# A change to a kernel

A Trainium2 kernel in raw Bass. Each change is traced through the code before it is run; then its result is given, and at the end why.

## The inputs

The reference program's inputs, by name, type and shape:

~~~text
L0_attn_a_hidden_states: float32 [8, 1024, 256]
L0_attn_a_mu_x: float32 [256]
L0_attn_a_W_x1: float32 [160, 256]
L0_attn_a_W_x2: float32 [256, 160]
L0_attn_a_x_bias: float32 [5, 256]
L0_attn_a_W_r: float32 [128, 256]
L0_attn_a_W_k: float32 [128, 256]
L0_attn_a_W_v: float32 [256, 256]
L0_attn_a_W_g: float32 [256, 256]
L0_attn_a_A_w: float32 [64, 256]
L0_attn_a_B_w: float32 [128, 64]
L0_attn_a_b_w: float32 [128]
L0_attn_a_bonus: float32 [4, 32]
L0_attn_a_gn_weight: float32 [256]
L0_attn_a_gn_bias: float32 [256]
L0_attn_a_W_o: float32 [256, 256]
L0_attn_b_Wqkv: float32 [256, 768]
L0_attn_b_bqkv: float32 [768]
L0_attn_b_Wout: float32 [256, 256]
L0_attn_b_bout: float32 [256]
L0_ffn_fast_b: float32 [16, 16]
L0_ffn_w_fc: float32 [1024, 256]
L0_ffn_w_proj: float32 [256, 1024]
L0_ffn_u: float32 [1024, 16]
L0_ffn_v: float32 [16, 256]
L0_ffn_gate: float32 []
~~~

## The kernel

This version passes the check below. Parts that the changes do not touch are left out, as marked.

~~~python
import math
from contextlib import ExitStack
import numpy as np
from concourse import mybir
F32 = mybir.dt.float32
BF16 = mybir.dt.bfloat16
F32R = mybir.dt.float32r
I32 = mybir.dt.int32
ALU = mybir.AluOpType
ACT = mybir.ActivationFunctionType
AX = mybir.AxisListType
P = 128
BATCH, SEQ, DIM = 8, 1024, 256
KT = DIM // P
TOKENS = BATCH * SEQ
BANK = 512
CHUNK = BANK
CT = CHUNK // P
CHUNKS = TOKENS // CHUNK
EPS = 1e-5
HEADS_A, KD, VD, LOWRANK, GATERANK, MIXES = 4, 128, 256, 32, 64, 5
# ... lines 22 to 28 left out
HIDDEN, RANK = 1024, 16
HT = HIDDEN // P
HEADS, HD, GROUP = 16, 16, 4
GROUPS = HEADS // GROUP
QB = SEQ // P
HALVES = SEQ // BANK
MAIN = 3 * HD
BIASROWS = 2 * QB - 2
SHIFTROW = MAIN + BIASROWS
STACK = SHIFTROW + 2
ROWGROUPS = P // STACK
def slopes():
    start = 2 ** (-2 ** (-(math.log2(HEADS) - 3)))
    mantissa, exponent = np.frexp(np.asarray([start ** i for i in range(HEADS)], dtype=np.float32))
    return [(2 * float(m), 2.0 ** (int(e) - 1)) for m, e in zip(mantissa, exponent)]
def constants():
    c = {"c_ident": np.eye(P, dtype=np.float32)}
    s, t = np.arange(P)[:, None] % BLOCK, np.arange(BLOCK)[None, :]
    parts = [(s == t) | (s // 2 == t // 2) & (s % 2 == 0) & (t % 2 == 1)]
    for level in range(1, NEARBY):
        m = 1 << level
        parts.append(((s // (2 * m) == t // (2 * m)) & (s // m % 2 == 0))[:, t[0] // m % 2 == 1])
    c["c_mask"] = np.concatenate(parts, 1).astype(np.float32)
    q, power = np.arange(SEQ), np.asarray([power for _, power in slopes()])[:, None, None]
    picked = (q[None, :] // P == np.arange(QB)[:, None]).astype(np.float32)
    i, j = np.arange(QB)[:, None], q[None, :] // P
    sign, near = np.where(i == j, np.where(i < CT, -1, 1), np.sign(i - j)), np.arange(P)
    c["c_qrows"] = np.concatenate([(picked * (q % P))[1:QB - 1], picked])
    c["c_krows"] = np.ones((STACK - SHIFTROW, SEQ))
    c["c_kbias"] = np.concatenate([-power * sign[1:QB - 1], power * (sign * (q % P) - P * np.abs(i - j))], 1)
    short = np.minimum(0, 2 * (near[None, :] - near[:, None]))
    short = np.stack([short, short.T]).reshape(2, P // STACK, STACK, P)
# ... lines 61 to 66 stand in the diff
    c = {k: v.astype(np.float32) for k, v in c.items()}
    return {k: np.ascontiguousarray(v) for k, v in c.items()}
class Ring:
    def __init__(self, places, free):
        self.places, self.free, self.taken, self.at = places, [free] * len(places), 0, {}
    def take(self, name, used_up):
        i = self.taken % len(self.places)
        self.taken += 1
        self.at[name] = self.places[i]
        before, self.free[i] = self.free[i], used_up
        return self.places[i], before
def side_by_side(*parts):
    running = [[steps * weight, part, 0] for steps, part, weight in parts]
    while running:
        part = min(running, key=lambda r: (r[2] + 0.5) / r[0])
        if next(part[1], running) is running:
            running.remove(part)
        part[2] += 1
def spread(ap, n):
    return ap.unsqueeze(len(ap.shape)).to_broadcast(list(ap.shape) + [n])
def token_tiles(dram):
    return dram.rearrange("b (t p) c -> p (b t) c", p=P)
def words(ap):
    return ap.bitcast(F32)
def tiled(ap):
    return ap.rearrange("(k p) n -> p k n", p=P)
def column(ap):
    return ap.rearrange("(p a) -> p a", a=1)
def recurrent_mixer(nc, banks, x_in, x_out, d):
    with nc.cleanup_on_exit(), ExitStack() as ctx:
        sb = lambda n, s, dt=F32: ctx.enter_context(nc.sbuf_tensor("a_" + n, s, dt))
        sem = lambda n: nc.alloc_semaphore("a_" + n)
# ... lines 99 to 125 left out
        offset = np.cumsum([0] + [CHUNK >> l for l in range(TREE + 1)]).tolist()
# ... lines 127 to 130 left out
        pair = [sb(f"pair{i}", [P, HEADS_A, P]) for i in range(2)]
# ... lines 132 to 137 left out
        rstd, half = sb("rstd", [P, CT * HEADS_A]), sb("half", [P, CT * HEADS_A])
# ... lines 139 to 186 left out
        def tensor(pe):
# ... lines 188 to 293 left out
            def output(c, i):
                tok, t = i * P, CT * c + i
                fresh, weights = t % QB == 0, pair[t % 2]
# ... lines 297 to 358 left out
        def scalar(act):
# ... lines 360 to 424 left out
            def pair_products(c, i):
                t = CT * c + i
                weights, near = pair[t % 2], masked[t % 2]
# ... lines 428 to 438 left out
                for at in range(0, P, BLOCK):
                    rows = slice(at, at + BLOCK)
                    last = act.activation(weights[rows, :, rows], near[rows, :, :], ACT.Copy)
# ... lines 442 to 489 left out
        def vector(dve):
# ... lines 491 to 502 left out
            def normalize(c):
# ... lines 504 to 506 left out
                for i in range(CT):
                    dve.tensor_scalar(xn[i][:, :], xs[c % X_BUFS][:, i, :], mean_var[:, i, 0:1], norm_rstd[:, i:i + 1],
                                      ALU.subtract, ALU.mult).then_inc(xn_made, 1)
# ... lines 510 to 517 left out
            def first_mix(c):
# ... lines 519 to 521 left out
                for kt in range(KT):
                    last = dve.scalar_tensor_tensor(out=mixed_x[:, kt, :], in0=deltas[c % 2][:, kt, :], scalar=mu_x[:, kt:kt + 1],
                                                    in1=xn_t[c % 2][:, kt, 1:], op0=ALU.mult, op1=ALU.add)
                last.then_inc(mixed_x_made, 1)
            def mix_in(c, first):
# ... lines 527 to 529 left out
                for i in (first, first + 1):
# ... lines 531 to 535 left out
                    dve.scalar_tensor_tensor(out=mix(j)[:, kt, :], in0=ring.at["mu", c, j, kt], scalar=x_bias[:, n, kt:kt + 1],
                                             in1=deltas[c % 2][:, kt, :], op0=ALU.add, op1=ALU.mult).then_inc(mu_scaled, 1)
# ... lines 538 to 541 left out
            def gates(c, m):
                out = gate[c % 3][:, m, :]
                dve.wait_ge(g_tanh, 2 * c + m + 1)
                dve.scalar_tensor_tensor(out=out, in0=out, scalar=1.0, in1=ring.at["g", c, m],
                                         op0=ALU.add, op1=ALU.mult).then_inc(gated, 1)
            def level(c, l):
# ... lines 548 to 559 left out
                dve.tensor_tensor(blocks(qs[l + 1][:, :])[:, :, 1, :], blocks(qs[l][:, :])[:, :, 1, :],
                                  spread(tot[:, :, 0], 1 << l), ALU.mult)
                dve.tensor_tensor(tots[l + 1], tot[:, :, 0], tot[:, :, 1], ALU.mult).then_inc(tree_dve, 1)
            def pair_products(c, i):
                t = CT * c + i
                near = masked[t % 2]
# ... lines 566 to 569 left out
                dve.tensor_tensor(near[:, :, :], products[:, :, 0:BLOCK],
                                  mask[:, 0:BLOCK].unsqueeze(1).to_broadcast([P, HEADS_A, BLOCK]), ALU.mult).then_inc(masked_made, 1)
                dve.wait_ge(masked_made, t + 1)
                for l in range(1, NEARBY):
# ... lines 574 to 577 left out
                    dve.copy_predicated(upper(near[:, :, :], l), picked, moved).then_inc(levels_added, 1)
            def carry_over(c, i):
# ... lines 580 to 587 left out
                else:
                    dve.scalar_tensor_tensor(out=then[:, :], in0=now[:, :], scalar=totals[c % 2][TREE][:, i:i + 1],
                                             in1=kv[:, 0:HV], op0=ALU.mult, op1=ALU.add).then_inc(state_made, 1)
            groups = lambda ap: ap.rearrange("p t (h n) -> p (t h) n", n=HV)
            def power(c):
                dve.wait_ge(o_squared, c + 1)
                dve.tensor_reduce(rstd[:, :], groups(o_sq), axis=AX.X, op=ALU.add).then_inc(o_power, 1)
            def scale(c):
                o = o_bufs[c % 2]
                dve.wait_ge(o_rstd, c + 1)
                dve.tensor_tensor(groups(o[:, :, :]), groups(o[:, :, :]), spread(rstd[:, :], HV), ALU.mult).then_inc(o_scaled, 1)
# ... lines 599 to 602 left out
            def get_ready():
# ... lines 604 to 606 left out
                dve.tensor_scalar(gn_w[:, :], gn_w[:, :], 0.5, None, ALU.mult)
                dve.tensor_scalar(gn_b[:, :], gn_b[:, :], 0.5, None, ALU.mult)
                dve.wait_ge(summed, 1)
                dve.tensor_scalar(v_mean[:, :], v_mean[:, :], 1.0 / HV, None, ALU.mult).then_inc(summed, 1)
# ... lines 611 to 619 left out
            for c in TURNS:
# ... lines 621 to 629 left out
                on(c - 1, power)
# ... lines 631 to 653 left out
        def gpsimd(pool):
# ... lines 655 to 675 left out
            def level(c, l):
# ... lines 677 to 690 left out
                if l == TREE // 2:
                    for own in (qs[0][:, 0::2], ks[0][:, 1::2]):
                        pool.tensor_scalar(own, own, bonus[:, 0:1], 1.0, ALU.mult, ALU.mult)
                pool.tensor_tensor(blocks(ks[l + 1][:, :])[:, :, 0, :], blocks(ks[l][:, :])[:, :, 0, :],
                                   spread(tot[:, :, 1], 1 << l), ALU.mult).then_inc(tree_pool, 1)
            def carry_over(c, i):
# ... lines 697 to 700 left out
                pool.tensor_tensor(spread_state[(t + 1) % 2][:, :, :], state[(t + 1) % 2][:, :].unsqueeze(1).to_broadcast([P, HEADS_A, HV]),
                                   spread(by_head[:, :], HV), ALU.mult).then_inc(state_spread, 1)
            def root_out(c):
                pool.wait_ge(o_power, c + 1)
                pool.tensor_scalar(rstd[:, :], rstd[:, :], 1.0 / HV, EPS, ALU.mult, ALU.add).then_inc(o_eps, 1)
                pool.wait_ge(o_eps, c + 1)
                pool.tensor_tensor(rstd[:, :], rstd[:, :], half[:, :], ALU.pow).then_inc(o_rstd, 1)
            def gate_out(c):
                pool.wait_ge(o_t_made, 2 * c + 2)
                pool.wait_ge(gated, 2 * c + 2)
                pool.tensor_tensor(o_t[:, :, :], o_t[:, :, :], gate[c % 3][:, :, :], ALU.mult).then_inc(o_gated, 1)
            for s in pair:
# ... lines 713 to 780 left out
def feed_forward(nc, banks, x_in, x_out, d, tag, prepared):
    with nc.cleanup_on_exit(), ExitStack() as ctx:
        sb = lambda n, s, dt=F32: ctx.enter_context(nc.sbuf_tensor(f"{tag}_{n}", s, dt))
        sem = lambda n: nc.alloc_semaphore(f"{tag}_{n}")
# ... lines 785 to 848 left out
        def tensor(pe):
# ... lines 850 to 886 left out
            def normalize(c):
                x_hi, x_lo = x_hi_bufs[c % 2], x_lo_bufs[c % 2]
                yield from steps(3)
                for kt in range(KT):
                    b = normal[(3 * c + kt) % 2]
                    chunk, part = divmod(3 * c + kt - 2, 3)
# ... lines 893 to 997 left out
        def vector(dve):
            def prepare_weights():
# ... lines 1000 to 1002 left out
                def find_scales(w, rows, cols, scale, first_row, base):
# ... lines 1004 to 1007 left out
                    dve.tensor_scalar(scale[:, 0:rows], scale[:, 0:rows], 1.0 / (cols * P), 1e-5, ALU.mult, ALU.max).then_inc(scales, 1)
                    dve.wait_ge(scales, base + 2)
                    dve.tensor_scalar(upper[:, these], scale[:, 0:rows], 0.5, None, ALU.mult)
                    dve.tensor_scalar(lower[:, these], scale[:, 0:rows], -0.5, None, ALU.mult).then_inc(scales, 1)
# ... lines 1012 to 1029 left out
                dve.tensor_scalar(gate_fc[:, :], gate_fc[:, :], gate[:, 0:1], None, ALU.mult).then_inc(u_steps, 1)
                dve.wait_ge(u_steps, 2)
                dve.tensor_tensor(u[:, :, :], u[:, :, :], spread(gate_fc[:, :], RANK), ALU.mult).then_inc(u_steps, 1)
# ... lines 1033 to 1051 left out
                for kt in range(KT):
                    dve.tensor_scalar(diagonal[:, kt, :], ident[:, :], scale_proj[:, kt:kt + 1], None, ALU.mult).then_inc(diagonal_made, 1)
# ... lines 1054 to 1066 left out
            def normalize(c):
# ... lines 1068 to 1074 left out
                for i in range(CT):
                    dve.tensor_scalar(xn[i][:, :], x[:, i, :], mean_var[:, i, 0:1], norm_rstd[:, i:i + 1],
                                      ALU.subtract, ALU.mult).then_inc(xn_made, 1)
# ... lines 1078 to 1107 left out
            def down(c):
                for i in range(CT):
# ... lines 1110 to 1114 left out
                    dve.tensor_tensor(scaled_out[use % 2][:, :], back[use % 3][:, 0:DIM], scale_row[:, :], ALU.mult).then_inc(y_scaled, 1)
# ... lines 1116 to 1188 left out
                sp.wait_ge(row_made, KT)
                for name, t in kept.items():
                    prepared[name] = nc.dram_tensor(f"ffn_{name}", t.shape, t.dtype, kind="Internal").ap()
                    sp.dma_start(words(prepared[name]), words(t[:])).then_inc(kept_moved, 16)
            else:
                for name, t in kept.items():
                    sp.dma_start(words(t[:]), words(prepared[name])).then_inc(kept_moved, 16)
                for c in range(1, X_BUFS - 1):
                    load(c)
            for c in range(CHUNKS):
                load(c + X_BUFS - 1)
                store(c)
            for i in range(X_BUFS):
                sp.wait_ge(x_out_sem[i], 16 * len(range(i, CHUNKS, X_BUFS)))
            sp.wait_ge(kept_moved, 16 * len(kept))
        with nc.Block() as block:
            block.tensor(tensor)
            block.scalar(scalar)
            block.vector(vector)
            block.gpsimd(gpsimd)
            block.sync(sync)
def attention(nc, banks, x_in, x_out, d):
    with nc.cleanup_on_exit(), ExitStack() as ctx:
        sb = lambda n, s, dt=F32: ctx.enter_context(nc.sbuf_tensor("b_" + n, s, dt))
        sem = lambda n: nc.alloc_semaphore("b_" + n)
        GW = GROUP * HD
        VW = HD + 1
        SLOT = P // GROUP
        SETS, X_BUFS = 3, 2
        ALL = BATCH * GROUPS
        PAIRS = GROUP // ROWGROUPS
# ... lines 1220 to 1225 stand in the diff
        w_out = [sb(f"w_out_{part}", [P, KT, DIM], F32R) for part in ("hi", "lo")]
        b_qk, scale_qk = sb("b_qk", [P, GROUPS]), sb("scale_qk", [P, 1])
        b_scaled = sb("b_scaled", [P, GROUPS])
        b_v, b_v_wide, b_out = sb("b_v", [P, KT]), sb("b_v_wide", [P, KT, P]), sb("b_out", [P, DIM])
        q_stack = sb("q_stack", [P, SETS * PAIRS, SEQ], F32R)
        k_stack = sb("k_stack", [P, SETS * PAIRS, SEQ], F32R)
        stats, mean_var = sb("stats", [P, QB, 6]), sb("mean_var", [P, QB, 2])
        norm_rstd, minus_half = sb("norm_rstd", [P, QB]), sb("minus_half", [P, QB])
        minus_mean = sb("minus_mean", [P, QB])
        xs = [sb(f"x{i}", [P, QB, DIM]) for i in range(X_BUFS)]
        xn = [sb(f"xn{i}", [P, DIM]) for i in range(2)]
        x_his = [sb(f"x_hi{i}", [P, KT, SEQ], F32R) for i in range(2)]
        x_los = [sb(f"x_lo{i}", [P, KT, SEQ], F32R) for i in range(2)]
        qk = sb("qk", [P, SEQ])
        qk_hi, qk_lo = sb("qk_hi", [P, SEQ], F32R), sb("qk_lo", [P, SEQ], F32R)
        vs = [sb(f"v{i}", [P, QB, HEADS, VW]) for i in range(2)]
        half_max = sb("half_max", [P, GROUP * QB, HALVES])
        row_max = sb("row_max", [P, 2, GROUP * QB])
        shift, shift_full = sb("shift", [2 * GROUP * QB, P], F32R), sb("shift_full", [2 * GROUP * QB, P])
        P_BUFS = 6
        p_t = [sb(f"p_t{i}", [P, 2, BANK]) for i in range(P_BUFS)]
        pv = sb("pv", [P, BANK])
        recip = sb("recip", [P, CT * GROUP])
        att = sb("att", [P, QB, DIM])
        att_hi, att_lo = ([sb(f"att_{part}{i}", [P, KT, P], F32R) for i in range(2)] for part in ("hi", "lo"))
        raw_qk, raw_v, raw_out = p_t[0], p_t[1][:, :, 0:DIM], p_t[2][:, :, 0:DIM]
        y = [sb(f"y{i}", [P, DIM]) for i in range(2)]
        shift_dram = [nc.dram_tensor(f"b_shift_dram{i}", (2, GROUP, SEQ), F32R, kind="Internal").ap() for i in range(2)]
        k_bias = nc.dram_tensor("b_k_bias", (HEADS, BIASROWS, SEQ), F32R, kind="Internal").ap()
        scores, values = [banks[:, 0:2, :], banks[:, 2:4, :]], banks[:, 4, :]
        x_in_sem, x_out_sem = [sem(f"x_in{i}") for i in range(X_BUFS)], [sem(f"x_out{i}") for i in range(X_BUFS)]
        ident_in, qk_weights_in, v_weights_in, out_weights_in = sem("ident_in"), sem("qk_weights_in"), sem("v_weights_in"), sem("out_weights_in")
        bias_cast, tables_cast, scaled = sem("bias_cast"), sem("tables_cast"), sem("scaled")
        half_set, cleared, widened = sem("half_set"), sem("cleared"), sem("widened")
        weights_hi, weights_split = sem("weights_hi"), sem("weights_split")
        bias_ready, bias_made = sem("bias_ready"), sem("bias_made")
        stacked = [sem(f"stacked{i}") for i in range(SETS * GROUP)]
        shift_out, shift_in = sem("shift_out"), [sem(f"shift_in{i}") for i in range(2)]
        stats_made, moments = sem("stats_made"), sem("moments")
        eps_added, norm_scale = sem("eps_added"), sem("norm_scale")
        xn_made, first_xn_made = sem("xn_made"), sem("first_xn_made")
# ... lines 1267 to 1272 stand in the diff
        col_scores, p_made, weighed = sem("col_scores"), sem("p_made"), sem("weighed")
        pv_made, pv_turned, recip_made, att_made = sem("pv_made"), sem("pv_turned"), sem("recip_made"), sem("att_made")
        att_turned, att_hi_made, att_lo_made = sem("att_turned"), sem("att_hi_made"), sem("att_lo_made")
        y_ready, y_made, y_added, x_biased = sem("y_ready"), sem("y_made"), sem("y_added"), sem("x_biased")
        QK_WEIGHTS, OUT_WEIGHTS, TABLES = GROUPS + 2, KT + 2, 2 * ROWGROUPS + 2
        misc = Ring([banks[:, i, :] for i in (5, 6, 7)], (cleared, 1))
        STEPS, STACKS, VALUES, NORMALIZE = GROUP * HALVES * QB, 2, QB, 1 + QB
        LEAD, TURN = 16, 2
        def schedule(attend, maxima, stacks, make_values, normalize, row_parts=1):
            rows = maxima()
            def lead():
                for _ in range(STEPS + LEAD):
                    for _ in range(row_parts):
                        next(rows)
                    yield
            for g in range(1 - GROUPS, ALL):
                b, last = (g - 1) // GROUPS + 1, g % GROUPS == GROUPS - 1
                side_by_side(*([(STEPS, attend(g, rows), 1)] if g >= 0 else []),
                             *([(STEPS + LEAD, lead(), 1)] if g == -1 else []),
                             *([(STACKS, stacks(g + 2), 3)] if 0 <= g + 2 < ALL else []),
                             *([(VALUES, make_values(b), 1)] if last and b < BATCH else []),
                             *([(NORMALIZE, normalize(b), 1)] if g % GROUPS == 1 and b < BATCH else []))
        def row_turns():
            for n in range(ALL * STEPS + 2 * TURN):
# ... lines 1297 to 1302 stand in the diff
                    for pair in range(PAIRS):
                        for rg in range(ROWGROUPS):
                            yield (g * HALVES + half) * QB + kb, half, kb, pair, rg
        def tails(weigh, conclude):
            waiting = []
            def values_of(t, part):
                if t >= 0:
                    use, kb = divmod(t, QB)
                    weigh(t, use, kb, part)
                    if kb == QB - 1 and part:
                        waiting.append(conclude(use // HALVES, use % HALVES))
            def step():
                if waiting and next(waiting[0], waiting) is waiting:
                    waiting.pop(0)
            def follow(t, pair):
                if pair == 0:
                    if (t - 2) % QB == 0:
                        values_of(t - 2, 0)
                        values_of(t - 2, 1)
                        step()
                    else:
                        values_of(t - 2, 1)
                elif (t - 1) % QB:
                    values_of(t - 1, 0)
                    step()
            def finish():
                end = ALL * HALVES * QB
                values_of(end - 2, 1)
                values_of(end - 1, 0)
                values_of(end - 1, 1)
                while waiting:
                    step()
# ... lines 1335 to 1338 left out
        slot_of = lambda g: g % SETS * GROUP
        def place(g, i):
            return i // PAIRS * STACK, g % SETS * PAIRS + i % PAIRS
        def stack_head(queue, g, i):
# ... lines 1343 to 1348 left out
            queue.dma_start(words(k_stack[first + MAIN:first + SHIFTROW, slot, :]),
                            words(k_bias[g % GROUPS * GROUP + i])).then_inc(stacked[s], 16)
        def tensor(pe):
            def add_block_bias(out, g, pair, rg, variant):
                rows = slice(rg * STACK, (rg + 1) * STACK)
                for part in range(PARTS):
                    cols = slice(part * STACK, (part + 1) * STACK)
                    last = pe.matmul(out[:, cols], tables[rows, g % GROUPS * PAIRS + pair, 1 - variant, part, :], unit[rows, :],
                                     start=False, stop=part == PARTS - 1, tile_position=(rg * STACK, 0))
# ... lines 1358 to 1398 left out
            def make_stacks(g):
                b, hg = divmod(g, GROUPS)
# ... lines 1401 to 1404 left out
                for half in range(HALVES):
                    cols = slice(half * BANK, (half + 1) * BANK)
                    m, (used, n) = misc.take(("qk", g, half), (qk_made, 2 * g + half + 1))
                    pe.wait_ge(used, n)
                    in_three(m, lambda part, kt: w_qk[part][:, kt, hg * 2 * GW:(hg + 1) * 2 * GW], lambda part, kt: x[part][:, kt, cols], qk_ready)
                    yield
            def find_maxima():
                pe.wait_ge(tables_cast, 16 * TABLES)
                for g, turn, pair, qb, half, rg in row_turns():
                    if g and turn == TURN:
                        m, (used, n) = misc.take(("turn", g - 1), (shift_copied, g))
                        pe.wait_ge(used, n)
                        pe.wait_ge(row_max_made, g)
                        pe.transpose(m[0:2 * GROUP * QB, 0:P], row_max[:, :, :].rearrange("p a n -> p (a n)"),
                                     ident[:, :]).then_inc(max_turned, 1)
                    if g < ALL:
                        first, slot = place(g, pair + rg * PAIRS)
                        rows, here, at = slice(first, first + SHIFTROW), qb // CT == half, qb % CT * P
                        m, (used, n) = misc.take(("max", g, turn), (half_max_made, STEPS * g + turn + 1))
                        if turn % (STEPS // PAIRS) < ROWGROUPS:
                            pe.wait_ge(stacked[slot_of(g) + pair + rg * PAIRS], 112 * (g // SETS + 1))
                        pe.wait_ge(used, n)
                        last = pe.matmul(m, q_stack[rows, slot, qb * P:(qb + 1) * P], k_stack[rows, slot, half * BANK:(half + 1) * BANK],
                                         start=True, stop=not here, tile_position=(first, 0))
                        if not here:
                            last.then_inc(row_scores, 1)
                        yield
                        if here:
                            add_block_bias(m[:, at:at + P], g, pair, rg, int(qb >= CT)).then_inc(row_scores, 1)
                        yield
            def weigh(t, use, kb, part):
                b, hg = divmod(use // HALVES, GROUPS)
# ... lines 1437 to 1443 stand in the diff
                                     tile_position=(0, i * SLOT))
                last.then_inc(weighed, 1)
            def conclude(g, half):
                b, hg = divmod(g, GROUPS)
                use = HALVES * g + half
                m, (used, n) = misc.take(("pv", g, half), (att_made, use + 1))
                pe.wait_ge(used, n)
                pe.wait_ge(pv_made, use + 1)
                for i in range(CT):
                    last = pe.transpose(m[:, i * P:(i + 1) * P], pv[:, i * P:(i + 1) * P], ident[:, :])
                last.then_inc(pv_turned, 1)
                yield
                if (hg, half) != (GROUPS - 1, HALVES - 1):
                    return
                pe.wait_ge(att_made, use + 1)
                for i in range(QB + 1):
                    if i < QB:
                        m, (used, n) = misc.take(("att", b, i), (att_lo_made, QB * b + i + 1))
                        pe.wait_ge(used, n)
                        for kt in range(KT):
                            last = pe.transpose(m[:, kt * P:(kt + 1) * P], att[:, i, kt * P:(kt + 1) * P], ident[:, :])
                        last.then_inc(att_turned, 1)
                        if i == 0:
                            continue
                    turned, tile = (att_hi[(i - 1) % 2], att_lo[(i - 1) % 2]), QB * b + i
                    m, (used, n) = misc.take(("y", b, i - 1), (y_made, tile))
                    pe.wait_ge(used, n)
                    pe.wait_ge(att_lo_made, tile)
                    if tile == 1:
                        pe.wait_ge(weights_split, 3)
                    in_three(m[:, 0:DIM], lambda part, kt: turned[part][:, kt, :], lambda part, kt: w_out[part][:, kt, :], y_ready)
                    yield
            def attend(g, rows):
                b = g // GROUPS
                pe.wait_ge(shift_in[g % 2], 16 * ROWGROUPS * (g // 2 + 1))
                pe.wait_ge(v_made, QB * (b + 1))
# ... lines 1480 to 1486 stand in the diff
                                     start=True, stop=not here, tile_position=(first, 0))
                    if not here:
                        last.then_inc(col_scores, 1)
                    next(rows, None)
                    if here:
                        add_block_bias(out[:, at:at + P], g, pair, rg, int(kb < CT)).then_inc(col_scores, 1)
                    next(rows, None)
                    if rg == ROWGROUPS - 1:
                        follow(t, pair)
                    yield
            follow, finish_tails = tails(weigh, conclude)
            pe.wait_ge(ident_in, 16)
            pe.wait_ge(cleared, 1)
            schedule(attend, find_maxima, make_stacks, make_values, normalize, row_parts=2)
            finish_tails()
        def scalar(act):
            def normalize(b):
                x_hi = x_his[b % 2]
                yield
                for i in range(0, QB, 2):
                    yield
                    act.wait_ge(xn_turned, 4 * b + i // 2 + 1)
                    if b >= 2:
                        act.wait_ge(qk_ready, 2 * GROUPS * (b - 1))
                        act.wait_ge(v_ready, QB * (b - 1))
                    act.activation(x_hi[:, :, i * P:(i + 2) * P], misc.at["xn", b, i].rearrange("p (k n) -> p k n", k=KT),
                                   ACT.Copy).then_inc(x_hi_made, 1)
                    yield
            def make_values(b):
                v = vs[b % 2]
                for i in range(QB):
                    act.wait_ge(v_ready, QB * b + i + 1)
                    if b >= 2:
                        act.wait_ge(weighed, 2 * HALVES * QB * GROUPS * (b - 1))
                    act.activation(v[:, i, :, 0:HD], by_head(misc.at["v", b, i][:, 0:DIM]), ACT.Copy).then_inc(v_made, 1)
                    yield
            def make_stacks(g):
                hg = g % GROUPS
                for half in range(HALVES):
# ... lines 1526 to 1530 left out
                    if g:
                        for i in range(GROUP):
# ... lines 1533 to 1538 left out
                    if use == 1:
# ... lines 1540 to 1542 left out
                        for i in range(PAIRS, GROUP):
                            stack_head(act, 0, i)
                    yield
            def find_maxima():
                for g, turn, *_ in row_turns():
                    if g and turn == TURN + 1:
                        m = misc.at["turn", g - 1][0:2 * GROUP * QB, 0:P]
# ... lines 1550 to 1554 left out
            def weigh(t, use, kb, part):
                if kb == QB - 1 and part:
# ... lines 1557 to 1560 left out
            def conclude(g, half):
                b, hg = divmod(g, GROUPS)
                yield
                if (hg, half) != (GROUPS - 1, HALVES - 1):
# ... lines 1565 to 1581 left out
            def attend(g, rows):
                for t, half, kb, pair, rg in turns(g):
                    if rg == ROWGROUPS - 1:
                        use = 2 * t + pair
                        act.wait_ge(col_scores, ROWGROUPS * (use + 1))
                        if use >= P_BUFS:
# ... lines 1588 to 1590 left out
                        act.activation(p_t[use % P_BUFS][:, :, :], scores[use % 2], ACT.Exp, scale=slopes()[pair][0]).then_inc(p_made, 1)
                    next(rows, None)
                    if rg == ROWGROUPS - 1:
                        follow(t, pair)
# ... lines 1595 to 1600 left out
        def vector(dve):
# ... lines 1602 to 1606 left out
            def normalize(b):
# ... lines 1608 to 1618 left out
                if b == 0:
                    dve.wait_ge(qk_weights_in, 16 * QK_WEIGHTS)
                    dve.tensor_scalar(b_scaled[:, :], b_qk[:, :], scale_qk[:, 0:1], None, ALU.mult).then_inc(scaled, 1)
                    split(0, raw_qk, w_qk)
                yield
                for i in range(0, QB, 2):
                    if b == 0:
# ... lines 1626 to 1628 left out
                        dve.tensor_scalar(xn[1][:, :], x[:, i + 1, :], minus_mean[:, i + 1:i + 2], norm_rstd[:, i + 1:i + 2],
                                          ALU.add, ALU.mult).then_inc(first_xn_made, 1)
                    yield
                    here = slice(i * P, (i + 2) * P)
                    dve.wait_ge(x_hi_made, 4 * b + i // 2 + 1)
                    if b >= 2:
                        dve.wait_ge(qk_ready, 2 * GROUPS * (b - 1))
                        dve.wait_ge(v_ready, QB * (b - 1))
                    dve.tensor_tensor(x_los[b % 2][:, :, here], misc.at["xn", b, i].rearrange("p (k n) -> p k n", k=KT),
                                      x_his[b % 2][:, :, here].bitcast(F32), ALU.subtract).then_inc(x_lo_made, 1)
# ... lines 1639 to 1654 left out
            def find_maxima():
                for g, turn, pair, qb, half, rg in row_turns():
                    if g and turn == 0:
# ... lines 1658 to 1660 left out
                        both = lambda i: half_max[:, :, i].unsqueeze(1).to_broadcast([P, 2, GROUP * QB])
                        dve.tensor_tensor(row_max[:, :, :], both(0), both(1), ALU.min).then_inc(row_max_made, 1)
                    if g < ALL:
# ... lines 1664 to 1666 left out
                        dve.tensor_reduce(half_max[:, (pair + rg * PAIRS) * QB + qb, half:half + 1], misc.at["max", g, turn],
                                          axis=AX.X, op=ALU.max, negate=True).then_inc(half_max_made, 1)
                    yield
            def weigh(t, use, kb, part):
                pass
            def conclude(g, half):
                b, hg = divmod(g, GROUPS)
                use = HALVES * g + half
                slots = misc.at["pv", g, half].rearrange("p (t h n) -> p t h n", t=CT, h=GROUP)
# ... lines 1676 to 1683 left out
                dve.tensor_tensor(att[:, half * CT:(half + 1) * CT, hg * GW:(hg + 1) * GW].rearrange("p t (h n) -> p t h n", n=HD),
                                  slots[:, :, :, 0:HD], spread(by_tile, HD), ALU.mult).then_inc(att_made, 1)
                yield
                if (hg, half) != (GROUPS - 1, HALVES - 1):
# ... lines 1688 to 1699 left out
            def attend(g, rows):
                for t, half, kb, pair, rg in turns(g):
                    next(rows, None)
                    if rg == ROWGROUPS - 1:
                        follow(t, pair)
# ... lines 1705 to 1713 left out
        def gpsimd(pool):
            def normalize(b):
# ... lines 1716 to 1722 left out
                pool.tensor_scalar(minus_mean[:, :], mean_var[:, :, 0], -1.0, None, ALU.mult)
# ... lines 1724 to 1727 left out
                for i in range(0, QB, 2):
# ... lines 1729 to 1731 left out
                    for j in range(2 if b else 1):
                        pool.tensor_scalar(xn[j][:, :], x[:, i + j, :], minus_mean[:, i + j:i + j + 1], norm_rstd[:, i + j:i + j + 1],
                                           ALU.add, ALU.mult).then_inc(xn_made, 1)
# ... lines 1735 to 1739 left out
                    if (b, i) == (0, QB - 2):
                        pool.dma_start(unit[:, :], d["c_unit"]).then_inc(tables_cast, 16)
# ... lines 1742 to 1752 left out
            def make_stacks(g):
                for half in range(HALVES):
                    use, cols = 2 * g + half, slice(half * BANK, (half + 1) * BANK)
                    pool.wait_ge(qk_hi_made, use + 1)
                    pool.wait_ge(qk_made, use + 1)
                    if g:
                        for i in range(GROUP):
                            pool.wait_ge(stacked[slot_of(g - 1) + i], 112 * ((g - 1) // SETS + 1))
                    pool.tensor_tensor(qk_lo[:, cols], qk[:, cols], qk_hi[:, cols].bitcast(F32), ALU.subtract).then_inc(qk_lo_made, 1)
                    yield
            def find_maxima():
                lo = slice(0, GROUP * QB)
                for g, turn, *_ in row_turns():
                    if g and turn == TURN + 1:
                        pool.wait_ge(shift_copied, g)
                        if g >= 2:
                            pool.wait_ge(shift_out, 16 * (g - 1))
                        pool.tensor_copy(shift[:, :], shift_full[:, :]).then_inc(shift_hi, 1)
                        pool.wait_ge(shift_hi, g)
                        pool.tensor_tensor(shift[lo, :], shift_full[lo, :], shift[lo, :].bitcast(F32), ALU.subtract).then_inc(shift_made, 1)
                    yield
            def weigh(t, use, kb, part):
                pass
            def conclude(g, half):
                b, hg = divmod(g, GROUPS)
                yield
                if (hg, half) != (GROUPS - 1, HALVES - 1):
                    return
                for i in range(QB):
                    x, tile = xs[b % X_BUFS][:, i, :], QB * b + i
                    pool.wait_ge(y_made, tile + 1)
                    pool.wait_ge(x_biased, tile + 1)
                    pool.tensor_tensor(x, x, y[tile % 2][:, :], ALU.add).then_inc(y_added, 1)
# ... lines 1786 to 1791 stand in the diff
                    yield
            follow, finish_tails = tails(weigh, conclude)
            pool.memset(minus_half[:, :], -0.5).then_inc(half_set, 1)
            every_slot = lambda ap: ap.unsqueeze(1).to_broadcast([ap.shape[0], SETS * PAIRS, SEQ])
            pool.wait_ge(x_in_sem[0], 16)
            pool.dma_start(k_bias, d["c_kbias"]).then_inc(bias_cast, 16)
            for first in range(0, P, STACK):
                pool.dma_start(q_stack[first + MAIN:first + SHIFTROW, :, :], every_slot(d["c_qrows"])).then_inc(tables_cast, 16)
                pool.dma_start(k_stack[first + SHIFTROW:first + STACK, :, :], every_slot(d["c_krows"])).then_inc(tables_cast, 16)
            pool.wait_ge(half_set, 1)
            schedule(attend, find_maxima, make_stacks, make_values, normalize)
            finish_tails()
        def sync(sp):
            def load(b):
                if b < BATCH:
                    i = b % X_BUFS
                    if b >= X_BUFS:
                        sp.wait_ge(x_out_sem[i], 16 * (b // X_BUFS))
                    sp.dma_start(xs[i][:, :, :], token_tiles(x_in)[:, b * QB:(b + 1) * QB, :]).then_inc(x_in_sem[i], 16)
            def normalize(b):
                for _ in range(NORMALIZE):
                    yield
            def make_values(b):
                for _ in range(VALUES):
                    yield
            def make_stacks(g):
                yield
                yield
                sp.wait_ge(bias_cast, 16)
                sp.wait_ge(qk_hi_made, 2 * (g + 1))
                sp.wait_ge(qk_lo_made, 2 * (g + 1))
                if g >= SETS:
                    sp.wait_ge(col_scores, STEPS * (g - SETS + 1))
                for i in range(GROUP):
                    if g or i < PAIRS:
                        stack_head(sp, g, i)
            def find_maxima():
                for after, turn, *_ in row_turns():
                    if after and turn == TURN + 1:
                        g = after - 1
                        slots = slice(g % SETS * PAIRS, (g % SETS + 1) * PAIRS)
                        sp.wait_ge(shift_made, g + 1)
                        if g >= 2:
                            sp.wait_ge(shift_in[g % 2], 16 * ROWGROUPS * (g // 2))
                        sp.dma_start(words(shift_dram[g % 2].rearrange("a h (b n) -> (a h b) n", n=P)), words(shift[:, :])).then_inc(shift_out, 16)
                        sp.wait_ge(shift_out, 16 * (g + 1))
                        for rg in range(ROWGROUPS):
                            rows = slice(rg * STACK + SHIFTROW, (rg + 1) * STACK)
                            sp.dma_start(words(q_stack[rows, slots, :]),
                                         words(shift_dram[g % 2][:, rg * PAIRS:(rg + 1) * PAIRS, :])).then_inc(shift_in[g % 2], 16)
                    yield
            def weigh(t, use, kb, part):
                pass
            def conclude(g, half):
                b, hg = divmod(g, GROUPS)
                yield
                if (hg, half) != (GROUPS - 1, HALVES - 1):
                    return
                for i in range(QB):
                    yield
                    if b == BATCH - 1 and i % 2:
                        sp.wait_ge(y_added, QB * b + i + 1)
                        sp.dma_start(token_tiles(x_out)[:, QB * b + i - 1:QB * b + i + 1, :], xs[b % X_BUFS][:, i - 1:i + 1, :]).then_inc(x_out_sem[b % X_BUFS], 16)
                if b == BATCH - 1:
                    return
# ... lines 1857 to 1867 stand in the diff
            load(0)
            sp.dma_start(raw_qk[:, :, :], tiled(d["Wqkv"][:, 0:2 * DIM])).then_inc(qk_weights_in, 16)
            sp.dma_start(scale_qk[:, :], d["c_qkscale"]).then_inc(qk_weights_in, 16)
            for g in range(GROUPS):
                sp.dma_start(b_qk[:, g:g + 1], column(d["bqkv"][g * P:(g + 1) * P])).then_inc(qk_weights_in, 16)
            sp.dma_start(raw_v, tiled(d["Wqkv"][:, 2 * DIM:3 * DIM])).then_inc(v_weights_in, 16)
            sp.dma_start(raw_out, tiled(d["Wout"])).then_inc(out_weights_in, 16)
            for kt in range(KT):
                sp.dma_start(b_v[:, kt:kt + 1], column(d["bqkv"][2 * DIM + kt * P:2 * DIM + (kt + 1) * P])).then_inc(out_weights_in, 16)
            sp.dma_start(b_out[:, :], d["bout"].partition_broadcast(P)).then_inc(out_weights_in, 16)
            load(1)
            schedule(attend, find_maxima, make_stacks, make_values, normalize)
            finish_tails()
            for i in range(X_BUFS):
                stores = BATCH // X_BUFS + (QB // 2 - 1 if i == (BATCH - 1) % X_BUFS else 0)
                sp.wait_ge(x_out_sem[i], 16 * stores)
        with nc.Block() as block:
            block.tensor(tensor)
            block.scalar(scalar)
            block.vector(vector)
            block.gpsimd(gpsimd)
            block.sync(sync)
def build(nc, d, out):
    with ExitStack() as ctx:
        banks = ctx.enter_context(nc.psum_tensor("banks", [P, 8, BANK], F32))
        between = [nc.dram_tensor(f"x{i}", (BATCH, SEQ, DIM), F32, kind="Internal").ap() for i in range(3)]
        recurrent_mixer(nc, banks, d["hidden_states"], between[0], d)
        prepared = {}
        feed_forward(nc, banks, between[0], between[1], d, "ffn1", prepared)
        attention(nc, banks, between[1], between[2], d)
        feed_forward(nc, banks, between[2], out, d, "ffn2", prepared)
# ... lines 1899 to 1901 left out
def lay_out(name, a):
    a = np.asarray(a)
    if name in GROUPED:
        qk = a[..., 0:2 * DIM].reshape(a.shape[:-1] + (2, GROUPS, DIM // GROUPS))
        a = np.concatenate([np.swapaxes(qk, -3, -2).reshape(a.shape[:-1] + (2 * DIM,)), a[..., 2 * DIM:]], -1)
    if name in TRANSPOSED:
        a = a.T
    if name in BY_PARTITION:
        a = np.moveaxis(a.reshape(a.shape[:-1] + (-1, P)), -1, 0)
    return np.ascontiguousarray(a.reshape(1, 1) if a.ndim == 0 else a)
# ... lines 1912 to 1924 left out
~~~

## The check

Each version is built for the chip and then run in the instruction-level simulator with its race detector on. The run must end, and the outputs must be finite and agree with the reference within bounds. A version can fail by a data race, a semaphore race, a deadlock, NaN or inf, wrong values, a read of memory that it has not written, or a refusal by the build. The simulator fills memory that was never written with NaN and refuses most reads of bytes that still belong to an earlier tile.

## Change 1, to the kernel above

~~~diff
--- before.py
+++ after.py
@@ -61,6 +61,10 @@
     by_head = power[:, :, :, None, None] * short
     c["c_block"] = by_head.reshape(GROUPS, ROWGROUPS, GROUP // ROWGROUPS, 2, P // STACK, STACK, P).transpose(
         1, 5, 0, 2, 3, 4, 6).reshape(P, HEADS // ROWGROUPS, 2, P // STACK, P)
+    two_ways = 2 * np.minimum(0, near[:, None] - near[None, :])
+    two_ways = np.stack([two_ways, two_ways.T])
+    slope = np.asarray([unit * power for unit, power in slopes()]).reshape(GROUPS, 1, ROWGROUPS, GROUP // ROWGROUPS, 1, 1)
+    c["c_fall"] = np.exp(slope * two_ways[None, :, None, None]).transpose(0, 1, 4, 3, 2, 5)
     c["c_unit"] = np.tile(np.eye(STACK), (ROWGROUPS, 1))
     c["c_qkscale"] = np.concatenate([np.repeat([HD ** -0.5 / unit for unit, _ in slopes()[:GROUP]], HD),
                                      np.ones(GROUP * HD)])[:, None]
@@ -1220,6 +1224,7 @@
         PARTS = P // STACK
         WIDTH = BANK // 2
         ident, unit = sb("ident", [P, P]), sb("unit", [P, STACK], BF16)
+        falls = [sb(f"fall{i}", [P, PAIRS, ROWGROUPS, P]) for i in range(HALVES)]
         tables = sb("tables", [P, HEADS // ROWGROUPS, 2, PARTS, P], BF16)
         w_qk = [sb(f"w_qk_{part}", [P, KT, 2 * DIM], F32R) for part in ("hi", "lo")]
         w_v = [sb(f"w_v_{part}", [P, KT, DIM], F32R) for part in ("hi", "lo")]
@@ -1267,6 +1272,7 @@
         xn_turned, x_hi_made, x_lo_made = sem("xn_turned"), sem("x_hi_made"), sem("x_lo_made")
         v_ready, v_made = sem("v_ready"), sem("v_made")
         qk_ready, qk_hi_made, qk_made, qk_lo_made = sem("qk_ready"), sem("qk_hi_made"), sem("qk_made"), sem("qk_lo_made")
+        fall_in, p_fallen = [sem(f"fall_in{i}") for i in range(HALVES)], sem("p_fallen")
         row_scores, half_max_made = sem("row_scores"), sem("half_max_made")
         row_max_made, max_turned = sem("row_max_made"), sem("max_turned")
         shift_hi, shift_copied, shift_made = sem("shift_hi"), sem("shift_copied"), sem("shift_made")
@@ -1297,6 +1303,14 @@
                 g, turn = divmod(n, STEPS)
                 half, qb, pair = turn // 2 % HALVES, turn // 2 // HALVES % QB, turn // 2 // HALVES // QB
                 yield g, turn, pair, qb, half, 1 - turn % 2
+        def falls_of(g):
+            return g % GROUPS > 0
+        def fallen(t):
+            g, at = divmod(t, HALVES * QB)
+            before = (g - 1 - (g - 1) // GROUPS) * HALVES * CT if g else 0
+            return PAIRS * (before + (min(at, CT) + max(0, at - (HALVES * QB - CT)) if falls_of(g) else 0))
+        def fall_loads(g):
+            return g // GROUPS * (GROUPS - 1) + g % GROUPS
         def turns(g):
             for half in range(HALVES):
                 for kb in range(QB):
@@ -1437,7 +1451,10 @@
                 v, cols = vs[b % 2], slice(part * WIDTH, (part + 1) * WIDTH)
                 if kb == 0 and part == 0 and use:
                     pe.wait_ge(pv_made, use)
-                pe.wait_ge(p_made, 2 * t + 2)
+                if falls_of(use // HALVES) and kb // CT == use % HALVES:
+                    pe.wait_ge(p_fallen, fallen(t + 1))
+                else:
+                    pe.wait_ge(p_made, 2 * t + 2)
                 for i in range(GROUP):
                     last = pe.matmul(values[i * SLOT:i * SLOT + VW, cols], v[:, kb, hg * GROUP + i, :],
                                      p_t[(2 * t + i % 2) % P_BUFS][:, i // 2, cols], start=kb == 0 and part == 0, stop=kb == QB - 1 and part == 1,
@@ -1480,7 +1497,7 @@
                 for t, half, kb, pair, rg in turns(g):
                     first, slot = place(g, pair + rg * PAIRS)
                     stack, use = slice(first, first + STACK), 2 * t + pair
-                    out, here, at = scores[use % 2][:, rg, :], kb // CT == half, kb % CT * P
+                    out, here, at = scores[use % 2][:, rg, :], kb // CT == half and not falls_of(g), kb % CT * P
                     if use >= 2:
                         pe.wait_ge(p_made, use - 1)
                     last = pe.matmul(out, k_stack[stack, slot, kb * P:(kb + 1) * P], q_stack[stack, slot, half * BANK:(half + 1) * BANK],
@@ -1786,6 +1803,13 @@
                     yield
             def attend(g, rows):
                 for t, half, kb, pair, rg in turns(g):
+                    if rg == ROWGROUPS - 1 and falls_of(g) and kb // CT == half:
+                        use, at = 2 * t + pair, kb % CT * P
+                        near = p_t[use % P_BUFS][:, :, at:at + P]
+                        if kb % CT == 0 and pair == 0:
+                            pool.wait_ge(fall_in[half], 16 * fall_loads(g))
+                        pool.wait_ge(p_made, use + 1)
+                        pool.tensor_tensor(near, near, falls[half][:, pair, :, :], ALU.mult).then_inc(p_fallen, 1)
                     next(rows, None)
                     if rg == ROWGROUPS - 1:
                         follow(t, pair)
@@ -1857,11 +1881,20 @@
                 sp.wait_ge(y_added, QB * (b + 1))
                 sp.dma_start(token_tiles(x_out)[:, b * QB:(b + 1) * QB, :], xs[b % X_BUFS][:, :, :]).then_inc(x_out_sem[b % X_BUFS], 16)
                 load(b + 2)
+            def load_fall(g, half):
+                at = g * HALVES * QB + (half * (HALVES * QB - CT) if g else 0)
+                if fallen(at):
+                    sp.wait_ge(p_fallen, fallen(at))
+                sp.dma_start(falls[half][:, :, :, :], d["c_fall"][g % GROUPS, half]).then_inc(fall_in[half], 16)
             def attend(g, rows):
                 for t, half, kb, pair, rg in turns(g):
                     next(rows, None)
                     if rg == ROWGROUPS - 1:
                         follow(t, pair)
+                    if (half, kb, pair, rg) == (0, 2, 0, 0) and falls_of(g):
+                        load_fall(g, 1)
+                    if (half, kb, pair, rg) == (0, QB - 2, 0, 0) and g + 1 < ALL and falls_of(g + 1):
+                        load_fall(g + 1, 0)
                     yield
             follow, finish_tails = tails(weigh, conclude)
             sp.dma_start(ident[:, :], d["c_ident"]).then_inc(ident_in, 16)
~~~

### Trace

1. The hunks, in order.
 - constants(): adds `c_fall` in DRAM, shape (GROUPS, HALVES, P, PAIRS, ROWGROUPS, P).
 - SBUF: `falls[0..1]`, each [128, 2, 2, 128] fp32, 2048 B per partition.
 - Semaphores: `fall_in[0..1]`, `p_fallen`.
 - Helpers: `falls_of`, `fallen`, `fall_loads`.
 - PE `weigh`: diagonal tiles of fall groups wait on `p_fallen` in place of `p_made`.
 - PE `attend`: `here` is false in fall groups, so no block bias is added there.
 - Pool `attend`: in-place multiply of `p_t[use % 6][:, :, at:at+128]` by `falls[half][:, pair]`.
 - SP `attend`: `load_fall(g, 1)` at (half 0, kb 2) and `load_fall(g + 1, 0)` at (half 0, kb 6).

2. Constants used below: QB = 8, CT = 4, HALVES = 2, GROUPS = 4, GROUP = 4, STACK = 48 + 14 + 2 = 64, ROWGROUPS = 2, PAIRS = 2, STEPS = 64, ALL = 32. One step of `turns` is one (half, kb, pair, rg), so a tile kb takes four steps and a half takes 32.

3. Is `c_fall` laid out as it is read? The slope has shape (4,1,2,2,1,1) and `two_ways` becomes (1,2,1,1,128,128). The product is (group, half, rg, pair, k, q), and the transpose gives (group, half, k, pair, rg, q). Head order g*4 + rg*2 + pair matches `place(g, pair + rg * PAIRS)`. For half 0 the sign is -1, so the linear bias is too large where q > k, and `2*min(0, k-q)` repairs it; half 1 uses the transpose. The values are right.

4. Can exp overflow without the block bias? The slopes are 2^(-(i+1)/2). Group 0 reaches 0.707 and is excluded by `g % GROUPS > 0`. Group 1 starts at 0.177, so the excess is at most about 2*127*0.177 = 45, and exp(45) is about 3.5e19. That is finite in fp32 and is multiplied back down.

5. Space. The attention tensors printed sum to about 200268 B before the change. With 4096 B more the sum is about 204364 B, against about 208 KiB, which the Trainium skill's SBUF page gives as usable. More than 8 KiB is left.

6. Operands. Pool's multiply has SBUF operands [128, 2, 128] only, so the GpSimd ban on PSUM is not touched. The DMA takes a [128, 2, 2, 128] source and destination of equal dtype. Both are legal.

7. Counts in `fallen`. At the start of group g it gives PAIRS * 8 * (fall groups before g). For g = 1: 0. For g = 2: `(2 - 1 - 0) * 2 * 4` = 8, times 2 = 16. Inside a fall group, tiles at 0..3 and 12..15 count. `weigh(t)` waits for `fallen(t + 1)`, which covers both pairs of t. Pool itself has passed `p_made >= use + 1`, so the p_t data is ordered through ACT, Pool and PE.

8. First loads on SP. In attend(0), kb 6 calls `load_fall(1, 0)`: at = 16, `fallen(16)` = 0, no wait. Pool in attend(1) waits `fall_in[0] >= 16 * fall_loads(1)` = 16, which this meets.

9. In attend(1), kb 2 (step 8) calls `load_fall(1, 1)`: at = 16 + 12 = 28, `fallen(28)` = 2 * 4 = 8. SP waits for tiles kb 0 to 3 of the same half, which Pool finishes around step 15, ahead of SP's own place. Does anything in steps 8 to 15 need SP? SP's shift move comes at row turn 3. The rows run 80 turns ahead, so in attend(1) step s is row turn 16 + s of group 2, and turn 3 of group 3 is at step 51. SP's stack work for group 3 also comes later (step 11). The wait of 8 can be met, and falls[1] is loaded.

10. Still in attend(1), kb 6 (step 24) calls `load_fall(2, 0)`: at = 2 * 16 = 32, `fallen(32)` = 16. The last read of falls[0] by group 1 is at count 8, but the value asked for is 16, which includes the four half 1 tiles kb 4 to 7. Their last Pool multiply belongs to step 63. SP therefore stops at step 24 until Pool has passed step 63 of the same group.

11. What has SP still to issue in that span? `schedule` runs `(STACKS, stacks(g + 2), 3)` beside attend(1), so stacks(3) has weight 2 * 3 = 6. Its turns come at keys 0.5/6, 1.5/6 and 2.5/6 = 0.417. SP's `make_stacks` yields twice and only in its third turn waits and calls `stack_head(sp, g, i)`. Attend's step 24 has key 24.5/64 = 0.383, and 0.417 falls after step 26. So the stack loads of group 3 sit behind the blocked wait in SP's in-order stream.

12. Does PE need these before step 63? The row turn 3 * 64 = 192 is reached after 80 + 64 turns plus 48, that is at step 48 of attend(1). There PE executes `pe.wait_ge(stacked[slot_of(g) + pair + rg * PAIRS], 112 * (g // SETS + 1))` with g = 3, value 224. At least the `k_bias` DMA of each `stack_head` adds to that semaphore, and for g = 3 the printed issuer is SP; ACT's calls of `stack_head` are `stack_head(act, 0, i)` for group 0 only. Without SP's loads, 224 is not reached.

13. Where does PE stop? Step 48 is half 1, kb 4, pair 0, rg 0. Its column matmul is issued, then `next(rows, None)` meets the wait. The rg 1 matmul of step 49 is never issued, so ACT's `col_scores >= ROWGROUPS * (use + 1)` for that use fails, and `p_made` does not advance for it. Pool stops at `p_made` with `p_fallen` = 8.

14. The circle: SP waits for `p_fallen` 16, Pool for `p_made`, ACT for `col_scores`, PE for `stacked`, and `stacked` for SP. Could another increment lift `p_fallen`? The only `.then_inc(p_fallen, 1)` is Pool's multiply. Nothing breaks the circle.

15. Remaining place: `load_fall` in attend(0) and in other groups with g % 4 = 0 waits only on earlier groups, so it is harmless; g % 4 = 3 makes no half 0 load. The first stuck point remains group 1.

16. Weighing: the constants, space, operands and the p_t chain close. The reload of falls[0] waits for too high a count, and SP's queue holds the stack loads that PE needs before that count can be reached. This does not depend on timing, so the forecast is a deadlock in attention's group 1, before any later fault could be met.

Verdict before the run: it deadlocks (chance of passing: 3 in 100).

### Result

The version deadlocked.

~~~text
DeadlockException: Deadlock detected!
simulate(): machine quiescent with 19 timeline(s) still parked — deadlock:
  core 0 I-18987: parked on SemWait { wait: SyncWait { sync_type: semaphore, id: 120, ant_name: Some("b_stacked2"), wait_mode: sem_ge_imm, wait_value: Some(224), wait_reg: None }, receive_overhead_ns: 12 }
  core 0 I-36409: parked on SemWait { wait: SyncWait { sync_type: semaphore, id: 158, ant_name: Some("b_col_scores"), wait_mode: sem_ge_imm, wait_value: Some(114), wait_reg: None }, receive_overhead_ns: 4 }
  core 0 I-41166: parked on SemWait { wait: SyncWait { sync_type: semaphore, id: 151, ant_name: Some("b_row_scores"), wait_mode: sem_ge_imm, wait_value: Some(193), wait_reg: None }, receive_overhead_ns: 7 }
[cut]
~~~

## Trying a fix

Step 10 found it. The cut message shows PE at `b_stacked2` 224 (group 3), ACT at `b_col_scores` 114 (use 56), and row turn 193. `load_fall` should wait for its table's last readers: the previous group's first CT tiles for half 0, everything before g for half 1.

~~~diff
--- before.py
+++ after.py
@@ -1883,5 +1883,5 @@
                 load(b + 2)
             def load_fall(g, half):
-                at = g * HALVES * QB + (half * (HALVES * QB - CT) if g else 0)
+                at = g * HALVES * QB - (0 if half else HALVES * QB - CT)
                 if fallen(at):
                     sp.wait_ge(p_fallen, fallen(at))
~~~

`load_fall(2, 0)` now asks for `fallen(20)` = 8, reached by step 15, before SP's step 24. `load_fall(2, 1)` asks for `fallen(32)` = 16, after group 1's last read of `falls[1]`; `load_fall(5, 0)` asks for 48. No wait counts later readers, and no table is overwritten early. Space is unchanged. What remains is a fault behind the deadlock, such as a value or a left-out wait. Chance of passing: 90 in 100.

The patched version passed the check.

The run confirms that the deadlock is gone and nothing behind it fails; the patched version was not run on a chip. It cures the fault and keeps both reloads ahead of use. The half 1 wait, also relaxed though it could be met, was not tested alone. "No wait counts later readers" is false for `load_fall(5, 0)`: group 3's last read of `falls[0]` is at count 40, and the 48 asked for also counts its eight multiplies with `falls[1]`. That is harmless, since the load is issued in attend(4), and the 48 multiplies all belong to groups before it. "row turn 193" is inexact: `b_row_scores` 193 is a count, reached by turn index 192.

## Why change 1 failed

The deciding rule is in the code: an engine's stream runs in order, so a wait on SP must be satisfiable without any load that SP issues after it. Before the change SP had no wait on `p_fallen`, and in the printed lines its loads for group g + 2 waited only for work ahead of them, such as `col_scores` of earlier groups. The same circle of waits would hang a chip (not run).

The trace in hindsight. The forecast of a deadlock was right. Steps 10 to 14 decided it and hold on a recount. The pass of the patched version bears them out, since only the awaited counts changed.

Step 4 is false in its numbers: "The slopes are 2^(-(i+1)/2)". The code takes `start ** i` from i = 0, so they are 2^(-i/2). Group 0 reaches 1, not 0.707, and group 1 starts at 0.25, not 0.177. The excess is at most 2 * 127 * 0.25 = 63.5, and exp(63.5) is about 3.8e27, still finite.

Step 12 leans partly on left-out lines for the other `stacked` increments; the parked wait settles that they did not suffice. The printed part of the message does not show SP's and Pool's waits; they follow from the code, and the pass of the patched version agrees with them.

To carry over. When a buffer reload and its wait are added to an engine's in-order stream, compute the count at which that buffer's last reader finishes, and check that the awaited count can be reached without anything queued behind the wait.
